# A change to a kernel

A Trainium2 kernel in raw Bass. Each change is traced through the code before it is run; then its result is given, and at the end why.

## The inputs

The reference program's inputs, by name, type and shape:

~~~text
x: float32 [1250, 512]
src: int32 [20000]
dst: int32 [20000]
edge_attr_4: float32 [20000, 4]
edge_attr_8: float32 [20000, 8]
L0_gnn_Wq: float32 [512, 512]
L0_gnn_Wk: float32 [512, 512]
L0_gnn_Wv: float32 [512, 512]
L0_gnn_Wo: float32 [512, 512]
L0_gnn_ln1_g: float32 [512]
L0_gnn_ln1_b: float32 [512]
L0_gnn_ln2_g: float32 [512]
L0_gnn_ln2_b: float32 [512]
L0_gnn_W1: float32 [512, 256]
L0_gnn_b1: float32 [256]
L0_gnn_W2: float32 [256, 512]
L0_gnn_b2: float32 [512]
L0_ffn_gate_w: float32 [8, 512]
L0_ffn_gate_b: float32 [8]
L0_ffn_w1: float32 [8, 512, 2048]
L0_ffn_b1: float32 [8, 2048]
L0_ffn_w2: float32 [8, 2048, 512]
L0_ffn_b2: float32 [8, 512]
L1_gnn_W_up0: float32 [128, 128]
L1_gnn_W_up1: float32 [128, 128]
L1_gnn_W_mlp1: float32 [8, 64]
L1_gnn_W_mlp2: float32 [64, 64]
L1_gnn_W_mlp3: float32 [64, 64]
L1_gnn_W_mlp4: float32 [64, 512]
L1_gnn_W_out0: float32 [256, 128]
L1_gnn_W_out1: float32 [256, 128]
L1_ffn_Wr_sp: float32 [512, 8]
L1_ffn_br_sp: float32 [8]
L1_ffn_Wr_fq: float32 [512, 8]
L1_ffn_br_fq: float32 [8]
L1_ffn_Ws1: float32 [512, 256]
L1_ffn_bs1: float32 [256]
L1_ffn_Ws2: float32 [256, 512]
L1_ffn_bs2: float32 [512]
L1_ffn_W1_sp: float32 [8, 512, 256]
L1_ffn_b1_sp: float32 [8, 256]
L1_ffn_W2_sp: float32 [8, 256, 512]
L1_ffn_b2_sp: float32 [8, 512]
L1_ffn_W1_fq: float32 [8, 512, 256]
L1_ffn_b1_fq: float32 [8, 256]
L1_ffn_W2_fq: float32 [8, 256, 512]
L1_ffn_b2_fq: float32 [8, 512]
~~~

## The kernel

This version passes the check below. Parts that the changes do not touch are left out, as marked.

~~~python
import math
from contextlib import ExitStack
import concourse.bass as bass
from concourse import mybir
F32 = mybir.dt.float32
F16 = mybir.dt.float16
F32R = mybir.dt.float32r
I32 = mybir.dt.int32
U32 = mybir.dt.uint32
ALU = mybir.AluOpType
ACT = mybir.ActivationFunctionType
X_AXIS = mybir.AxisListType.X
NODES, DIM, EDGES = 1250, 512, 20000
P = 125
TILES = NODES // P
# ... lines 16 to 23 stand in the diff
ETAIL = EDGES - EMAIN * LANES
ECOLS = EMAIN + 1
# ... lines 26 to 28 left out
GROUPS = (EDGES + BLOCKS * GROUP) // GROUP
# ... lines 30 to 37 left out
CHUNKS = [(0, 512), (512, 512), (1024, NODES - 1024)]
EXPERTS = 8
CAP0 = int(1.2 * NODES / EXPERTS)
ROWS0 = CAP0 + 1
# ... lines 42 to 44 left out
TILE_PARTS = ((0, P // 8 * 8), (P // 8 * 8, P))
# ... lines 46 to 49 left out
ROWS1 = TT1 * LANES
BANKS = ("sp", "fq")
SILU_2MOM = 1.679177
MUL = 128
# ... lines 54 to 60 left out
def gnn_moe_gnn_moe(nc, I, out):
# ... lines 62 to 66 left out
    def tile_in(stack, side="left"):
        return lambda name, shape, dt=F32: stack.enter_context(nc.sbuf_tensor(fresh(name), shape, dt, side=side))
    def bank_in(stack):
        return lambda name, shape, dt=F32: stack.enter_context(nc.psum_tensor(fresh(name), shape, dt))
    finished = []
    def sems_in(stack):
        def allocate(*names):
            handles = [nc.alloc_semaphore(name=fresh(n)) for n in names]
            stack.callback(finished.extend, handles)
            return handles
        return allocate
# ... lines 78 to 83 left out
    def dram(name, shape, dt=F32):
        return nc.dram_tensor(name, shape, dt, kind="Internal").ap()
    rec_dram = dram("rec_dram", (SLOTS, REC))
# ... lines 87 to 93 stand in the diff
    xin1 = {b: dram("xin1_" + b, (ROWS1, DIM)) for b in BANKS}
    yout1 = {b: dram("yout1_" + b, (ROWS1, DIM)) for b in BANKS}
    with top:
        sb = tile_in(top)
        X = sb("X", [P, TILES, DIM])
        FT = sb("FT", [128, KC, NODES])
        ident = sb("ident", [128, 128])
        ones = sb("ones", [128, 128])
        before = sb("before", [128, 128])
        earlier = sb("earlier", [128, 128])
        zeros = sb("zeros", [128, DIM])
        SLOT = TILES * DIM // 4
        in_x = [X[:].rearrange("p t d -> p (t d)")[:, SLOT * u:SLOT * u + NODES] for u in range(4)]
# ... lines 107 to 110 left out
        def front(KT, V, turnI, spotI, endI):
            with ExitStack() as st:
                sb, pb = tile_in(st), bank_in(st)
                dst_in, src_in, attr_in, x_in = sems_in(st)("dst_in", "src_in", "attr_in", "x_in")
                w_in = sems_in(st)("wq_in", "wk_in", "wv_in")
# ... lines 116 to 118 left out
                scattered = sems_in(st)("recs_scattered0", "recs_scattered1")
                stats_done, root_done, applied, turned, turned_moved = sems_in(st)(
# ... lines 121 to 129 stand in the diff
                a4, a8 = sb("a4", [LANES, ECOLS, 4]), sb("a8", [LANES, ECOLS, 8])
                pos, recs = sb("pos", [LANES, ECOLS], I32), sb("recs", [LANES, ECOLS, REC])
# ... lines 132 to 152 left out
                stats, mv = sb("stats", [P, TILES, 6]), sb("mv", [P, TILES, 2])
                root, rstd = sb("root", [P, TILES]), sb("rstd", [P, TILES])
# ... lines 155 to 169 stand in the diff
                def main_rows(ap):
                    return ap[0:EMAIN * LANES, :].rearrange("(p c) f -> p c f", p=LANES)
                with nc.Block() as block:
                    @block.sync
                    def _(sp):
# ... lines 175 to 190 left out
                        for i, name in enumerate(("L0_gnn_Wq", "L0_gnn_Wk", "L0_gnn_Wv")):
                            sp.dma_start(W[i][:], I[name].rearrange("(k p) n -> p k n", p=128)).then_inc(w_in[i], 16)
                        sp.wait_ge(applied, TILES)
                        for p0, p1 in TILE_PARTS:
                            sp.dma_start(x_dram[p0:p1], X[p0:p1]).then_inc(x_stored, 16)
                        for j in range(KC):
                            sp.wait_ge(moved, (j + 1) * len(CHUNKS))
                            for half in range(2):
# ... lines 199 to 215 stand in the diff
                    @block.gpsimd
                    def _(pool):
# ... lines 218 to 265 left out
                    def _(dve):
# ... lines 267 to 289 left out
                        def total(which):
                            dve.wait_ge(totals, which + 1)
                            step(nc.vector.tensor_reduce(totals_of[which][:], ps[:, TOTALS[which], 0:BLOCKS * WIDE]
                                                         .rearrange("p (b c) -> p b c", c=WIDE), X_AXIS, ALU.add))
                        def norm_x():
# ... lines 295 to 303 left out
                            for t in range(TILES):
                                nc.vector.tensor_scalar(X[:, t, :], X[:, t, :], mv[:, t, 0:1], rstd[:, t:t + 1],
                                                        ALU.subtract, ALU.mult).then_inc(applied, 1)
# ... lines 307 to 349 left out
                        for m in range(KC * len(CHUNKS)):
                            n = KC * len(CHUNKS) + m
                            _, j, c0, cn = jobs[n]
                            dve.wait_ge(upper_moved, 2 * (m + 1))
                            for half in range(2):
                                mine, others = slice(DK * half, DK * (half + 1)), slice(DK * (1 - half), DK * (2 - half))
                                last = nc.vector.tensor_tensor(KT[others, 2 * j + half, c0:c0 + cn], ps[mine, n % 8, 0:cn],
                                                               KT[mine, 2 * j + half, c0:c0 + cn].bitcast(F32), ALU.subtract)
# ... lines 358 to 374 stand in the diff
                        pe.wait_ge(halves_ready, 1)
                        pe.wait_ge(hots_ready, len(EDGE_PARTS))
                        chunks = [(part, c, min(WIDE, c1 - c0 - c)) for part, (c0, c1) in enumerate(EDGE_PARTS) for c in range(0, c1 - c0, WIDE)]
                        chunks.sort(key=lambda chunk: -chunk[2])
                        for which, sums in enumerate((ones16, before16)):
# ... lines 380 to 384 left out
                        for t in range(TILES):
# ... lines 386 to 388 left out
                            for k in range(KC):
                                last = nc.tensor.transpose(ps[:, t % 4, P * k:P * (k + 1)], X[:, t, 128 * k:128 * (k + 1)],
                                                           ident[:P, :P])
# ... lines 392 to 423 stand in the diff
                        nc.scalar.activation(recs[:, :, 4:8], a4[:], ACT.Copy).then_inc(recs_ready, 1)
                        nc.scalar.activation(recs[:, :, 8:16], a8[:], ACT.Copy).then_inc(recs_ready, 1)
                        act.wait_ge(stats_done, 1)
                        nc.scalar.activation(root[:], mv[:, :, 1], ACT.Sqrt, bias=tiny[:P, :]).then_inc(root_done, 1)
                        for t in range(TILES):
                            act.wait_ge(turned, t + 1)
                            nc.scalar.activation(HT[:, :, P * t:P * (t + 1)],
                                                 ps[:, t % 4, 0:KC * P].rearrange("p (k c) -> p k c", k=KC),
                                                 ACT.Copy).then_inc(turned_moved, 1)
                        for n, (which, j, c0, cn) in enumerate(jobs):
                            act.wait_ge(done, n + 1)
                            if which == 0:
                                if j >= 2 and c0 == 0:
# ... lines 437 to 465 stand in the diff
                stats_done, root_done, steps, params, applied = sems_in(st)(
# ... lines 467 to 473 left out
                with nc.Block() as block:
# ... lines 475 to 484 left out
                    def _(dve):
# ... lines 486 to 494 left out
                        if gain is None:
                            for t in range(TILES):
                                nc.vector.tensor_scalar(dst[:, t, :], src[:, t, :], mv[:, t, 0:1], rstd[:, t:t + 1],
                                                        ALU.subtract, ALU.mult).then_inc(applied, 1)
# ... lines 499 to 515 left out
        def turning(stack, src, dst, chunks, ready=None):
            chunks = chunks or [lambda t, k=k: src[:, t, 128 * k:128 * (k + 1)] for k in range(KC)]
            ps = bank_in(stack)("ps", [128, 4, 512])
            turned, moved = sems_in(stack)("turned", "moved")
            n = len(chunks)
            def pe_part(pe):
                for t in range(TILES):
                    if ready is not None:
                        pe.wait_ge(ready, t + 1)
                    if t >= 4:
                        pe.wait_ge(moved, t - 3)
                    for k in range(n):
                        last = nc.tensor.transpose(ps[:, t % 4, P * k:P * (k + 1)], chunks[k](t), ident[:P, :P])
                    last.then_inc(turned, 1)
            def act_part(act):
                for t in range(TILES):
                    act.wait_ge(turned, t + 1)
                    nc.scalar.activation(dst[:, :, P * t:P * (t + 1)],
                                         ps[:, t % 4, 0:n * P].rearrange("p (k c) -> p k c", k=n),
                                         ACT.Copy).then_inc(moved, 1)
            return pe_part, act_part
        def query_tiles(stack):
            sb = tile_in(stack)
            QF = sb("QF", [128, HEADS, P])
            QS = [sb(f"QS{par}", [128, 2, HEADS, 128], F32R) for par in range(2)]
            q_loaded, upper_ready, tiles_scored, tick = sems_in(stack)("q_loaded", "q_upper_ready", "tiles_scored", "query_tick")
            q_split = sems_in(stack)("q_split0", "q_split1")
            def stage(sp, i):
# ... lines 544 to 546 left out
                for half in range(2):
                    sp.dma_start(QF[DK * half:DK * (half + 1)], q_dram[:, :, bass.ds(i * P, P)]).then_inc(q_loaded, 16)
            def split(pool, i, par):
                pool.wait_ge(q_loaded, 32 * (i + 1))
                if not isinstance(i, int):
                    pool.wait_ge(tiles_scored, i - 1)
                    pool.sem_inc(tick, 1)
                nc.gpsimd.tensor_copy(QS[par][:, 0, :, 0:P], QF[:]).then_inc(upper_ready, 1)
                pool.wait_ge(upper_ready, 2 * i + 1)
                nc.gpsimd.tensor_tensor(QS[par][:, 1, :, 0:P], QF[:], QS[par][:, 0, :, 0:P].bitcast(F32),
                                        ALU.subtract).then_inc(upper_ready, 1)
                pool.wait_ge(upper_ready, 2 * i + 2)
                pool.sem_inc(q_split[par], 1)
            return QS, tiles_scored, q_split, stage, split
        def dense_params(stack, space):
# ... lines 562 to 573 left out
            def load(sp):
# ... lines 575 to 581 left out
                sp.dma_start(b2, row(I["L0_gnn_b2"]).broadcast_to([P, DIM])).then_inc(b2_in, 16)
                sp.dma_start(W2, I["L0_gnn_W2"].rearrange("(k p) n -> p k n", p=128)).then_inc(w2_in, 16)
# ... lines 584 to 590 stand in the diff
            SET = 4
            AHEAD, SETS = CRING // SET, GROUPS // SET
            EARLY_ROUNDS = 4
            with ExitStack() as st:
                sb, pb = tile_in(st), bank_in(st)
                RECS = sb("recs_in", [128, ETILES, REC])
# ... lines 597 to 608 left out
                ps = pb("ps", [128, REGIONS * REGION])
# ... lines 610 to 615 left out
                with nc.Block() as block:
                    @block.sync
                    def _(sp):
                        for part, (c0, c1) in enumerate(PARTS_OF_RECS):
                            sp.dma_start(RECS[:, c0:c1, :], rec_dram.rearrange("(p c) w -> p c w", p=128)[:, c0:c1, :]
# ... lines 621 to 627 stand in the diff
                        nc.gpsimd.iota(keys_by_tile[:], pattern=[[1, 2 * HALFB], [0, SET]], base=0, channel_multiplier=0,
                                       allow_small_or_imprecise_dtypes=True)
# ... lines 630 to 638 left out
                    def _(dve):
                        step = Chain(dve, steps)
                        nc.vector.memset(ps[:], 0.0).then_inc(cleared, 1)
# ... lines 642 to 686 left out
                    def _(act):
                        act.wait_ge(numbered, 1)
                        act.sem_inc(evicted, REGIONS)
                        for b in range(BLOCKS):
                            i, half = b // 2, b % 2
# ... lines 692 to 698 left out
                            for odd in range(2):
                                nc.scalar.activation(masks(i)[HALFB * half:HALFB * half + rows, odd:NODES:2],
                                                     ps[HALFB * odd:HALFB * odd + rows, first:first + HALFN], ACT.Ln,
                                                     bias=least[HALFB * odd:HALFB * odd + rows, :], scale=4.0).then_inc(logged, 1)
                            if b + REGIONS < BLOCKS:
# ... lines 704 to 717 stand in the diff
                mx, z, rz = sb("mx", [P, 2, HEADS]), sb("z", [P, 2, HEADS]), sb("rz", [P, HEADS])
# ... lines 719 to 729 stand in the diff
                PAIRS = HEADS // 2
                def two_tiles(r, step, first, last):
                    for par in range(2):
                        for h in range(HEADS):
                            after = 2 * HEADS - 1 - (HEADS * par + h) if last else 2
                            earlier = HEADS * par + h if first else 3
                            step(r, par, h, earlier, after)
                def pairs_before(r, par, h):
                    return HEADS * r + PAIRS * par + (h - 1) // 2 if h % 2 else HEADS * r + PAIRS * par + (h - 2) // 2
# ... lines 739 to 759 stand in the diff
                        split(pool, 1, 1)
                        with pool.Fori(1, TILES // 2) as r:
                            for par in range(2):
                                split(pool, 2 * r + par, par)
                    @block.tensor
                    def _(pe):
                        def scores(n):
                            i, h = n // HEADS, n % HEADS
                            if h == 0:
                                pe.wait_ge(q_split[i % 2], i // 2 + 1)
                            for c0, cn in CHUNKS:
                                for part in range(2):
# ... lines 772 to 778 stand in the diff
                            for s in range(TILES):
                                last = nc.tensor.transpose(turn_ps[:P, 128 * s:128 * s + P],
                                                           place_of[n][:, P * s:P * (s + 1)], ident[:P, :P])
                                if s in (HALF - 1, TILES - 1):
                                    last.then_inc(turned, 1)
# ... lines 784 to 799 left out
                        def step(r, par, h, earlier, after):
                            i = 2 * r + par
                            n = HEADS * i + h
                            if after >= 2 and n + 2 in scored_at:
                                pe.wait_ge(masked, older[n + 2] + 1)
# ... lines 805 to 812 left out
                                    spread_inverse(1 - par, i)
                            if after >= 1:
# ... lines 815 to 821 stand in the diff
                        for r in range(TILES // 2):
                            two_tiles(r, step, r == 0, r == TILES // 2 - 1)
                        pe.wait_ge(copied, 2 * HEADS * TILES)
# ... lines 825 to 828 left out
                    def _(dve):
                        def deepen(i):
                            nc.vector.scalar_tensor_tensor(out=masks(i), in0=masks(i), scalar=2.5e28, in1=masks(i),
                                                           op0=ALU.mult, op1=ALU.min).then_inc(deepened, 1)
                        def mask(n, par, h, pairs):
                            if h == 0:
# ... lines 835 to 842 stand in the diff
                                scale=1.0, scalar=-3e38, op0=ALU.add, op1=ALU.max,
                                accum_out=mx[:, par, h:h + 1]).then_inc(masked, 1)
                            dve.wait_ge(masked, n + 1)
                            nc.vector.tensor_scalar(mx[:, par, h:h + 1], mx[:, par, h:h + 1], -1.0, None,
                                                    ALU.mult).then_inc(shifted, 1)
                        def copy(n, h):
                            dve.wait_ge(turned, 2 * n + 1)
# ... lines 850 to 859 left out
                        def step(r, par, h, earlier, after):
                            i = 2 * r + par
                            n = HEADS * i + h
                            if after >= 2:
                                if second_older.get(n + 2) is not None:
                                    dve.wait_ge(turned, 2 * (second_older[n + 2] + 1))
# ... lines 866 to 890 left out
                    def _(act):
# ... lines 892 to 895 left out
                        def copy(n, h):
                            act.wait_ge(turned, 2 * (n + 1))
                            nc.scalar.activation(PT[:, h % 4, HALF:TILES, :],
                                                 turn_ps[:P, HALF * 128:TILES * 128].rearrange("p (s c) -> p s c", c=128)[:, :, 0:P],
                                                 ACT.Copy).then_inc(copied, 1)
                        def lift(i, par):
                            act.wait_ge(valued, PAIRS * (i + 1))
                            nc.scalar.activation(T[:, :, bass.ds(i * P, P)],
                                                 out_ps[:, par, 0:PAIRS * P].rearrange("p (q c) -> p q c", q=PAIRS),
                                                 ACT.Copy).then_inc(lifted, 1)
# ... lines 906 to 922 left out
        def dense(N, probs, best, bestI, params, edge_work, sync_work, pool_work):
# ... lines 924 to 926 left out
            with ExitStack() as st:
# ... lines 928 to 950 left out
                with nc.Block() as block:
# ... lines 952 to 1056 left out
                    def _(act):
# ... lines 1058 to 1061 left out
                        def back1(t):
# ... lines 1063 to 1065 left out
                            nc.scalar.activation(R1T[:, t % 2], turn_ps[:, 0:KC * P].rearrange("p (k c) -> p k c", k=KC),
                                                 ACT.Copy).then_inc(moved1, 1)
# ... lines 1068 to 1202 left out
        def edge_inputs(stack):
            sb = tile_in(stack)
            RECS = sb("RECS_mlp", [128, ETILES, REC])
# ... lines 1206 to 1215 left out
            def load(sp):
                sp.dma_start(RECS[:], rec_dram.rearrange("(p c) w -> p c w", p=128)).then_inc(loaded, 16)
                sp.wait_ge(blank, 1)
                for tile in range(8):
                    half = tile % 2
# ... lines 1221 to 1242 left out
        def edge_layers(stack, inputs, banks):
            RECS, W, done, out, fT, h1 = inputs
# ... lines 1245 to 1249 left out
            def where(step):
                r, rest = divmod(step, 8)
                stage, x = divmod(rest, 2)
# ... lines 1253 to 1255 left out
            def on_pe(pe, step):
                r, stage, x, batch, cols = where(step)
# ... lines 1258 to 1273 left out
            def on_act(act, step):
                r, stage, x, batch, cols = where(step)
# ... lines 1276 to 1294 left out
        def place_choices(N, best, bestI, weight, slot_in, slot_out, sync_work, load_rows, edges):
            with ExitStack() as st:
                sb, pb = tile_in(st), bank_in(st)
                steps, numbered, w8_ready, turned, first_out, second_out, compared, ranked = sems_in(st)(
# ... lines 1299 to 1308 left out
                (zeroed,) = sems_in(st)("zeroed")
# ... lines 1310 to 1316 left out
                ps = pb("ps", [128, 2, 2048])
# ... lines 1318 to 1469 left out
        def fill_zeros(sp, target, zeroed):
            n, rest = divmod(target.shape[0], 128)
            sp.dma_start(target[0:128 * n, :].rearrange("(n p) d -> p n d", p=128),
                         zeros[:].unsqueeze(1).to_broadcast([128, n, DIM])).then_inc(zeroed, 16)
            if rest:
                sp.dma_start(target[128 * n:128 * n + rest, :], zeros[:rest, :]).then_inc(zeroed, 16)
            return 16 * (2 if rest else 1)
# ... lines 1477 to 1669 left out
        def send_rows(stack, picks, turn_ps, up_ps):
# ... lines 1671 to 1676 left out
            W = sb("Wup", [128, 2, MUL])
# ... lines 1678 to 1682 left out
            jobs = [(t, *pick) for t in range(TILES) for pick in picks]
# ... lines 1684 to 1779 left out
        def messages(MSG, picks):
# ... lines 1781 to 1784 left out
            OHY, SUMS, LAG = 4, 4, 2
            with ExitStack() as st:
                sb, pb = tile_in(st), bank_in(st)
                RECS = sb("RECS", [128, ETILES, REC])
# ... lines 1789 to 1819 left out
                with nc.Block() as block:
# ... lines 1821 to 1855 left out
                    def _(pe):
# ... lines 1857 to 1865 left out
                        def sum_tile(t):
                            first, last_of = t % EPP == 0, t % EPP == EPP - 1
                            bank, ohs, pr = t % SUMS, ohy[:, t % OHY], prod[:, t % SUMS]
# ... lines 1869 to 1982 left out
        def tail(MSG, N, top_of, slots, expertI, load_bank, load_biases):
# ... lines 1984 to 1986 left out
            with ExitStack() as st:
# ... lines 1988 to 1998 left out
                W = sb("Wout", [128, 4, MUL])
# ... lines 2000 to 2017 left out
                jobs = [(m, c0, cn) for c0, cn in CHUNKS for m in range(2)]
                PLACE = 2
                with nc.Block() as block:
# ... lines 2021 to 2055 left out
                    def _(pe):
# ... lines 2057 to 2101 left out
                        def lift(n):
                            m, c0, cn = jobs[n]
# ... lines 2104 to 2274 left out
        def bank_weights(stack, bank, up=None):
# ... lines 2276 to 2306 left out
        def experts1(expertI, first, space, N_rows, slots_of_second, biases, picks, result):
# ... lines 2308 to 2311 left out
            with ExitStack() as st:
# ... lines 2313 to 2336 left out
                with nc.Block() as block:
# ... lines 2338 to 2340 left out
                    def _(sp):
                        def rows_of(n):
# ... lines 2343 to 2347 left out
                            sp.dma_start(xe[n % RING][:], xin1[BANKS[n // TT1]][rows, :]).then_inc(rows_in[n % RING], 16)
# ... lines 2349 to 2363 left out
                        for t in range(TILES):
                            sp.wait_ge(added, TILES + t + 1)
                            for p0, p1 in TILE_PARTS:
                                sp.dma_start(result[P * t + p0:P * t + p1, :], X[p0:p1, t, :]).then_inc(result_stored, 16)
# ... lines 2368 to 2373 left out
                    def _(pool):
# ... lines 2375 to 2378 left out
                        for n in range(N):
# ... lines 2380 to 2384 left out
                            pool.dma_start(yout1[BANKS[n // TT1]][rows, :], ye[n % STORES]).then_inc(stored[n % STORES], 16)
# ... lines 2386 to 2397 left out
                    def _(pe):
# ... lines 2399 to 2406 left out
                        def up(n):
                            W, _, loaded = resident[n // TT1]
# ... lines 2409 to 2427 left out
                        def down(n):
                            W = resident[n // TT1][1]
# ... lines 2430 to 2449 left out
                    def _(act):
                        def x_back(n):
# ... lines 2452 to 2454 left out
                            nc.scalar.activation(xT[:, n % 2, :, :], turn_ps[:, n % 2, :].rearrange("p (k n) -> p k n", k=KC),
                                                 ACT.Copy).then_inc(x_moved, 1)
                        x_back(0)
                        for s in range(N + 1):
                            if s + 1 < N:
                                x_back(s + 1)
                            if s >= 1:
# ... lines 2462 to 2464 left out
                                nc.scalar.activation(hidT[:, (s - 1) % 2], back_ps[:, (s - 1) % 2, 0:FF1].rearrange(
                                    "p (m n) -> p m n", m=FC), ACT.Copy).then_inc(hid_moved, 1)
# ... lines 2467 to 2500 left out
        with ExitStack() as attention:
            sb1 = tile_in(attention)
            KT, V = sb1("KT", [128, HEADS, NODES], F32R), sb1("V", [P, TILES, DIM])
            turnI, spotI = sb1("turnI", [128, GROUPS + 1], I32), sb1("spotI", [128, GROUPS], I32)
            endI = sb1("endI", [128, BLOCKS], I32)
            front(KT, V, turnI, spotI, endI)
            recycle()
            early_masks = tile_in(first_params, side="right")("early_masks", [128, EARLY, NODES])
            late_masks = sb1("late_masks", [P, TILES - EARLY, NODES])
            def masks(i):
# ... lines 2511 to 2525 stand in the diff
            weight = sb1("weight", [P, TILES, 2])
# ... lines 2527 to 2572 left out
~~~

## The check

Each version is built for the chip and then run in the instruction-level simulator with its race detector on. The run must end, and the outputs must be finite and agree with the reference within bounds. A version can fail by a data race, a semaphore race, a deadlock, NaN or inf, wrong values, a read of memory that it has not written, or a refusal by the build. The simulator fills memory that was never written with NaN and refuses most reads of bytes that still belong to an earlier tile.

## Change 1, to the kernel above

~~~diff
--- before.py
+++ after.py
@@ -16,8 +16,8 @@
 KC = DIM // 128
 HEADS, DK = 8, 64
 EARLY = 6
-RAW_TILES, RAW_HEADS = 8, 4
-RAWS = RAW_TILES * RAW_HEADS
+RAW_TILES, RAW_HEADS, RESIDENT = 9, 5, 4
+RAWS = RAW_HEADS * (RAW_TILES - 1) + RESIDENT
 LANES, EPP = 128, 1
 HALFB, BLOCKS, REGIONS, REGION, CRING = 64, 2 * TILES, 4, 1024, 12
 EMAIN = EDGES // LANES
@@ -87,7 +87,7 @@
     h3_dram = dram("h3_dram", (128, 512 * ECHUNKS))
     q_dram = dram("q_dram", (DK, HEADS, NODES))
     up_dram = dram("up_dram", (NODES, DIM))
-    raw_dram = dram("raw_dram", (RAWS - RAW_HEADS, P, NODES))
+    raw_dram = dram("raw_dram", (RAWS - RESIDENT, P, NODES))
     x_dram = dram("x_dram", (P, TILES, DIM))
     xin0 = dram("xin0", (EXPERTS * ROWS0 + 2 * NODES, DIM))
     yout0 = dram("yout0", (EXPERTS * ROWS0, DIM))
@@ -121,9 +121,10 @@
                     "ln_stats", "ln_root", "ln_applied", "x_turned", "turned_moved")
                 done, moved, upper_moved, v_moved = sems_in(st)(
                     "product_done", "product_moved", "upper_moved", "values_moved")
+                (v_done,) = sems_in(st)("values_done")
                 q_stored = sems_in(st)("queries_stored0", "queries_stored1")
                 x_stored, upper_split, q_split, raw_scored = sems_in(st)("x_stored", "upper_split", "queries_split", "raw_scored")
-                q_back = sems_in(st)(*[f"queries_back{u}" for u in range(4)])
+                q_back = sems_in(st)(*[f"queries_back{u}" for u in range(3)])
                 raw_moved = sems_in(st)("raw_moved_by_act", "raw_moved_by_dve")
                 raw_stored = sems_in(st)(*[f"raw_stored{u}" for u in range(4)])
                 srcI, dstI = sb("srcI", [LANES, ECOLS], I32), sb("dstI", [LANES, ECOLS], I32)
@@ -155,15 +156,21 @@
                 HT, QT = FT, sb("QT", [128, 2, NODES])
                 with ExitStack() as projecting:
                     W = [tile_in(projecting)(f"Wqkv{i}", [128, KC, DIM]) for i in range(3)]
-                QS = [sb(f"QS{u}", [128, 2, RAW_HEADS, P], F32R) for u in range(4)]
+                QS = [sb(f"QS{u}", [128, 2, RAW_HEADS, P], F32R) for u in range(3)]
                 ps = pb("ps", [128, 8, 512])
                 TOTALS = (6, 7)
                 raw_ps = [ps[:P, 3 * r:3 * r + 3, :].rearrange("p b n -> p (b n)") for r in range(2)]
                 QF = [QT[:].rearrange("p j n -> p (j n)")[:, RAW_HEADS * P * u:RAW_HEADS * P * (u + 1)]
-                      .rearrange("p (h c) -> p h c", h=RAW_HEADS) for u in range(4)]
+                      .rearrange("p (h c) -> p h c", h=RAW_HEADS) for u in range(3)]
                 PACED = 2 * BATCH
                 jobs = [(which, j, c0, cn) for which in range(2) for j in range(KC) for c0, cn in CHUNKS]
-                jobs += [(2, t, 0, DIM) for t in range(TILES)]
+                AHEAD_V = 2
+                def value_bank(t):
+                    return t if t < AHEAD_V else 6 + t % 2
+                def raw_head(m):
+                    return ((0, 2, 3, 4, 6) if m < RAWS - RESIDENT else (0, 2, 4, 6))[m % RAW_HEADS]
+                def raw_field(m):
+                    return (0, 2, 4, 6, 3).index(raw_head(m))
                 QK = 2 * KC * len(CHUNKS)
                 def main_part(ap):
                     return ap[0:EMAIN * LANES].rearrange("(p c) -> p c", p=LANES)
@@ -199,17 +206,22 @@
                                 sp.dma_start(q_dram[:, 2 * j + half, :], QT[DK * half:DK * (half + 1), j % 2, :]).then_inc(q_stored[j % 2], 16)
                         for b in range(2):
                             sp.wait_ge(q_stored[b], 16 * KC)
-                        for k in range(RAW_TILES):
-                            i = (k + 1) % RAW_TILES
-                            if k >= 4:
-                                sp.wait_ge(q_split, k - 3)
+                        def fetch_queries(k):
+                            tile = (k + 1) % RAW_TILES
+                            if k >= 3:
+                                sp.wait_ge(q_split, k - 2)
                             for half in range(2):
-                                sp.dma_start(QF[k % 4][DK * half:DK * (half + 1)], q_dram[:, 1:HEADS:2, P * i:P * (i + 1)]
-                                             ).then_inc(q_back[k % 4], 16)
-                        for n in range(RAWS - 4):
-                            sp.wait_ge(raw_moved[n % 2], n // 2 + 1)
+                                mine = slice(DK * half, DK * (half + 1))
+                                sp.dma_start(QF[k % 3][mine, 0:4], q_dram[:, 0:HEADS:2, P * tile:P * (tile + 1)]).then_inc(q_back[k % 3], 16)
+                                sp.dma_start(QF[k % 3][mine, 4:5], q_dram[:, 3:4, P * tile:P * (tile + 1)]).then_inc(q_back[k % 3], 16)
+                        for k in range(6):
+                            fetch_queries(k)
+                        for m in range(RAWS - RESIDENT):
+                            if m in (7, 12, 17):
+                                fetch_queries(6 + (m - 7) // 5)
+                            sp.wait_ge(raw_moved[m % 2], m // 2 + 1)
                             for p0, p1 in TILE_PARTS:
-                                sp.dma_start(raw_dram[n, p0:p1, :], in_x[n % 4][p0:p1]).then_inc(raw_stored[n % 4], 16)
+                                sp.dma_start(raw_dram[m, p0:p1, :], in_x[m % 4][p0:p1]).then_inc(raw_stored[m % 4], 16)
                         sp.wait_ge(x_stored, 32)
                         for u in range(4):
                             sp.wait_ge(raw_stored[u], 32 * (RAWS // 4 - 1))
@@ -358,17 +370,18 @@
                             last.then_inc(moved, 1)
                         def split_lower(k):
                             dve.wait_ge(upper_split, k + 1)
-                            nc.vector.tensor_tensor(QS[k % 4][:, 1], QF[k % 4], QS[k % 4][:, 0].bitcast(F32), ALU.subtract
+                            nc.vector.tensor_tensor(QS[k % 3][:, 1], QF[k % 3], QS[k % 3][:, 0].bitcast(F32), ALU.subtract
                                                     ).then_inc(q_split, 1)
-                        for k in range(4):
+                        for k in range(3):
                             split_lower(k)
-                        for n in range(1, RAWS, 2):
-                            dve.wait_ge(raw_scored, n + 1)
-                            if n >= 4:
-                                dve.wait_ge(raw_stored[n % 4], 32 * (n // 4))
-                            nc.vector.tensor_copy(in_x[n % 4], raw_ps[1][:, 0:NODES]).then_inc(raw_moved[1], 1)
-                            if n % 4 == 1 and 4 <= n // 4 + 3 < RAW_TILES:
-                                split_lower(n // 4 + 3)
+                        dve.wait_ge(x_stored, 32)
+                        for m in range(1, RAWS, 2):
+                            dve.wait_ge(raw_scored, m + 1)
+                            if m >= 4:
+                                dve.wait_ge(raw_stored[m % 4], 32 * (m // 4))
+                            nc.vector.tensor_copy(in_x[m % 4], raw_ps[1][:, 0:NODES]).then_inc(raw_moved[1], 1)
+                            if m in (7, 11, 17, 21, 27, 31):
+                                split_lower(m // 5 + 2)
                     @block.tensor
                     def _(pe):
                         pe.wait_ge(consts, 2)
@@ -392,32 +405,40 @@
                             last.then_inc(turned, 1)
                         pe.wait_ge(turned_moved, TILES)
                         for n, (which, j, c0, cn) in enumerate(jobs):
-                            if n in (0, QK // 2, QK):
+                            if n in (0, QK // 2):
                                 pe.wait_ge(w_in[which], 16)
                             if n >= 8:
-                                pe.wait_ge(moved, min(n - 7, QK))
-                            if n >= QK + 8:
-                                pe.wait_ge(v_moved, n - 7 - QK)
+                                pe.wait_ge(moved, n - 7)
                             for k in range(KC):
-                                if which < 2:
-                                    last = nc.tensor.matmul(ps[:, n % 8, 0:cn], W[which][:, k, 128 * j:128 * (j + 1)],
-                                                            HT[:, k, c0:c0 + cn], start=k == 0, stop=k == KC - 1)
-                                else:
-                                    last = nc.tensor.matmul(ps[:P, n % 8, :], HT[:, k, P * j:P * (j + 1)],
-                                                            W[2][:, k, :], start=k == 0, stop=k == KC - 1)
+                                last = nc.tensor.matmul(ps[:, n % 8, 0:cn], W[which][:, k, 128 * j:128 * (j + 1)],
+                                                        HT[:, k, c0:c0 + cn], start=k == 0, stop=k == KC - 1)
                             last.then_inc(done, 1)
+                        def project_values(t):
+                            for k in range(KC):
+                                last = nc.tensor.matmul(ps[:P, value_bank(t), :], HT[:, k, P * t:P * (t + 1)], W[2][:, k, :],
+                                                        start=k == 0, stop=k == KC - 1)
+                            last.then_inc(v_done, 1)
+                        pe.wait_ge(w_in[2], 16)
+                        pe.wait_ge(moved, QK - 8 + AHEAD_V)
+                        for t in range(AHEAD_V):
+                            project_values(t)
                         pe.wait_ge(moved, QK)
-                        pe.wait_ge(v_moved, TILES)
-                        for n in range(RAWS):
-                            k, h = n // RAW_HEADS, n % RAW_HEADS
+                        pe.wait_ge(v_moved, AHEAD_V)
+                        for m in range(RAWS):
+                            k = m // RAW_HEADS
                             pe.wait_ge(q_split, k + 1)
-                            if n >= 2:
-                                pe.wait_ge(raw_moved[n % 2], n // 2)
+                            if m >= 2:
+                                pe.wait_ge(raw_moved[m % 2], m // 2)
                             for c0, cn in CHUNKS:
                                 for part in range(2):
-                                    last = nc.tensor.matmul(raw_ps[n % 2][:, c0:c0 + cn], QS[k % 4][:, part, h, :],
-                                                            KT[:, 2 * h + 1, c0:c0 + cn], start=part == 0, stop=part == 1)
+                                    last = nc.tensor.matmul(raw_ps[m % 2][:, c0:c0 + cn], QS[k % 3][:, part, raw_field(m), :],
+                                                            KT[:, raw_head(m), c0:c0 + cn], start=part == 0, stop=part == 1)
                             last.then_inc(raw_scored, 1)
+                            t = m // 4 + AHEAD_V
+                            if m % 4 == 3 and t < TILES:
+                                if t >= AHEAD_V + 2:
+                                    pe.wait_ge(v_moved, t - 1)
+                                project_values(t)
                     @block.scalar
                     def _(act):
                         act.wait_ge(attr_in, 64)
@@ -437,29 +458,35 @@
                                     act.wait_ge(q_stored[j % 2], 32 * (j // 2))
                                 nc.scalar.activation(QT[:, j % 2, c0:c0 + cn], ps[:, n % 8, 0:cn], ACT.Copy,
                                                      scale=1.0 / math.sqrt(DK)).then_inc(moved, 1)
-                            elif which == 1:
+                            else:
                                 for half in range(2):
                                     mine = slice(DK * half, DK * (half + 1))
                                     nc.scalar.activation(KT[mine, 2 * j + half, c0:c0 + cn], ps[mine, n % 8, 0:cn], ACT.Copy
                                                          ).then_inc(upper_moved, 1)
-                            else:
-                                nc.scalar.activation(V[:, j, :], ps[:P, n % 8, :], ACT.Copy).then_inc(v_moved, 1)
+                        def move_values(t):
+                            act.wait_ge(v_done, t + 1)
+                            nc.scalar.activation(V[:, t, :], ps[:P, value_bank(t), :], ACT.Copy).then_inc(v_moved, 1)
                         def split_upper(k):
-                            act.wait_ge(q_back[k % 4], 32 * (k // 4 + 1))
-                            if k >= 4:
-                                act.wait_ge(raw_scored, RAW_HEADS * (k - 3))
-                            nc.scalar.activation(QS[k % 4][:, 0], QF[k % 4], ACT.Copy).then_inc(upper_split, 1)
+                            act.wait_ge(q_back[k % 3], 64 * (k // 3 + 1))
+                            if k >= 3:
+                                act.wait_ge(raw_scored, RAW_HEADS * (k - 2))
+                            nc.scalar.activation(QS[k % 3][:, 0], QF[k % 3], ACT.Copy).then_inc(upper_split, 1)
                         act.wait_ge(done, QK)
-                        for k in range(4):
-                            split_upper(k)
+                        split_upper(0)
+                        for t in range(AHEAD_V):
+                            move_values(t)
+                        split_upper(1)
+                        split_upper(2)
                         act.wait_ge(x_stored, 32)
-                        for n in range(0, RAWS, 2):
-                            act.wait_ge(raw_scored, n + 1)
-                            if n >= 4:
-                                act.wait_ge(raw_stored[n % 4], 32 * (n // 4))
-                            nc.scalar.activation(in_x[n % 4], raw_ps[0][:, 0:NODES], ACT.Copy).then_inc(raw_moved[0], 1)
-                            if n % 4 == 0 and 4 <= n // 4 + 3 < RAW_TILES:
-                                split_upper(n // 4 + 3)
+                        for m in range(0, RAWS, 2):
+                            act.wait_ge(raw_scored, m + 1)
+                            if m >= 4:
+                                act.wait_ge(raw_stored[m % 4], 32 * (m // 4))
+                            nc.scalar.activation(in_x[m % 4], raw_ps[0][:, 0:NODES], ACT.Copy).then_inc(raw_moved[0], 1)
+                            if m % 4 == 0 and m >= 4 and m // 4 - 1 + AHEAD_V < TILES:
+                                move_values(m // 4 - 1 + AHEAD_V)
+                            if m in (6, 10, 16, 20, 26, 30):
+                                split_upper(m // 5 + 2)
         def layer_norm(src, dst, gain=None, shift=None, add_to=None, turned_to=None, chunks=None, pool_work=None):
             with ExitStack() as st:
                 sb = tile_in(st)
@@ -584,7 +611,7 @@
                 sp.dma_start(g2, row(I["L0_gnn_ln2_g"]).broadcast_to([P, DIM])).then_inc(ln2_in, 16)
                 sp.dma_start(s2, row(I["L0_gnn_ln2_b"]).broadcast_to([P, DIM])).then_inc(ln2_in, 16)
             return sems, (Wo, W1, W2, g1, s1, g2, s2, b2, braw, Wraw, biasB), load
-        def count_edges(masks, stage, split, turnI, spotI, endI, fill_rows):
+        def count_edges(masks, stage, split, turnI, spotI, endI):
             HALFN = NODES // 2
             WIDEN = 626
             PARTS = [(0, 512), (512, HALFN - 512)]
@@ -621,7 +648,6 @@
                                          ).then_inc(loaded[part], 16)
                         sp.wait_ge(loaded[1], 16)
                         stage(sp, 0)
-                        fill_rows(sp)
                     @block.gpsimd
                     def _(pool):
                         nc.gpsimd.memset(least[:], 2.0 ** -60)
@@ -704,14 +730,14 @@
                                 act.wait_ge(logged, 2 * (b + 1))
                                 nc.scalar.activation(ps[:, first:first + HALFN], zeros[:, 0:1].to_broadcast([128, HALFN]),
                                                      ACT.Copy).then_inc(evicted, 1)
-        def attend(KT, V, masks, T, QS, tiles_scored, q_split, stage, split, load_params, rows_filled):
+        def attend(KT, V, masks, T, QS, tiles_scored, q_split, stage, split, load_params):
             with ExitStack() as st:
                 sb, pb = tile_in(st), bank_in(st)
                 scored, masked, shifted, probs_ready, turned, copied, valued, inverse, normed, tick = sems_in(st)(
                     "scored", "masked", "shifted", "probs_ready", "probs_turned", "turned_copied",
                     "pair_valued", "inverse_steps", "tile_normed", "tick")
                 spread, lifted, deepened = sems_in(st)("inverse_spread", "values_lifted", "mask_deepened")
-                (x_back,) = sems_in(st)("x_back")
+                zeroed, x_back = sems_in(st)("rows_zeroed", "x_back")
                 raw_in = sems_in(st)(*[f"raw_in{u}" for u in range(4)])
                 S = sb("S", [P, 2, NODES])
                 PT = sb("PT", [P, 4, TILES, P])
@@ -719,11 +745,14 @@
                 rz_wide, has = sb("rz_wide", [P, HEADS, DK]), sb("has", [P, 1])
                 score_ps, turn_ps, out_ps = pb("score_ps", [128, 1536]), pb("turn_ps", [128, 1536]), pb("out_ps", [128, 2, 512])
                 HALF = 4
-                MIXED = RAW_TILES * HEADS
-                steps_of = range(TILES * HEADS)
-                fresh_steps = [n for n in steps_of if n >= MIXED or n % 2 == 0]
+                raw_steps = [HEADS * i + h for i in range(RAW_TILES) for h in ((0, 2, 3, 4, 6) if i else (0, 2, 4, 6))]
+                fresh_steps = [n for n in range(TILES * HEADS) if n not in raw_steps]
+                raw_number = {n: j for j, n in enumerate(raw_steps)}
                 place_of = {n: S[:, q % 2, :] for q, n in enumerate(fresh_steps)}
-                place_of |= {2 * j + 1: in_x[j % 4] for j in range(RAWS)}
+                place_of |= {n: in_x[j % 4] for j, n in enumerate(raw_steps)}
+                last_fresh = [max(n for n in fresh_steps if n // HEADS == i) for i in range(TILES)]
+                zero_rows = [xin0[r:min(r + 512, EXPERTS * ROWS0), :] for r in range(0, EXPERTS * ROWS0, 512)]
+                zero_rows += [xin1[bank][r:min(r + 512, ROWS1), :] for bank in BANKS for r in range(0, ROWS1, 512)]
                 older = {n: [None, *fresh_steps][q] for q, n in enumerate(fresh_steps)}
                 second_older = {n: [None, None, *fresh_steps][q] for q, n in enumerate(fresh_steps)}
                 scored_at = {n: q + 1 for q, n in enumerate(fresh_steps)}
@@ -739,21 +768,24 @@
                 with nc.Block() as block:
                     @block.sync
                     def _(sp):
+                        zeros_in = 0
                         stage(sp, 1)
-                        for i in range(TILES):
-                            if 2 <= i + 1 < TILES:
+                        for i in range(1, TILES):
+                            if i + 1 < TILES:
                                 stage(sp, i + 1)
-                            if 1 <= i < RAW_TILES:
-                                for j in range(RAW_HEADS * i, RAW_HEADS * (i + 1)):
-                                    sp.wait_ge(turned, 2 * (2 * (j - 4) + 2))
-                                    for p0, p1 in TILE_PARTS:
-                                        sp.dma_start(in_x[j % 4][p0:p1], raw_dram[j - 4, p0:p1, :]).then_inc(raw_in[j % 4], 16)
-                        sp.wait_ge(turned, 2 * MIXED)
+                            for j in range(RESIDENT + RAW_HEADS * (i - 1), min(RESIDENT + RAW_HEADS * i, RAWS)):
+                                sp.wait_ge(turned, 2 * (raw_steps[j - 4] + 1))
+                                for p0, p1 in TILE_PARTS:
+                                    sp.dma_start(in_x[j % 4][p0:p1], raw_dram[j - RESIDENT, p0:p1, :]).then_inc(raw_in[j % 4], 16)
+                                if j % 2 == 0 and j // 2 - 2 < len(zero_rows):
+                                    zeros_in += fill_zeros(sp, zero_rows[j // 2 - 2], zeroed)
+                            if i == EARLY + 1:
+                                sp.wait_ge(masked, HEADS * EARLY)
+                                load_params(sp)
+                        sp.wait_ge(turned, 2 * (raw_steps[-1] + 1))
                         for p0, p1 in TILE_PARTS:
                             sp.dma_start(X[p0:p1], x_dram[p0:p1]).then_inc(x_back, 16)
-                        sp.wait_ge(masked, HEADS * EARLY)
-                        load_params(sp)
-                        rows_filled(sp)
+                        sp.wait_ge(zeroed, zeros_in)
                         sp.wait_ge(x_back, 32)
                     @block.gpsimd
                     def _(pool):
@@ -772,7 +804,7 @@
                                     last = nc.tensor.matmul(score_ps[:P, c0:c0 + cn], QS[i % 2][:, part, h, 0:P],
                                                             KT[:, h, c0:c0 + cn], start=part == 0, stop=part == 1)
                             last.then_inc(scored, 1)
-                            if h == (HEADS - 2 if i < RAW_TILES else HEADS - 1):
+                            if n == last_fresh[i]:
                                 pe.wait_ge(scored, scored_at[n])
                                 pe.sem_inc(tiles_scored, 1)
                         def turn(n):
@@ -815,7 +847,7 @@
                                 pe.wait_ge(copied, 2 * (n + 1))
                                 pe.wait_ge(probs_ready, n + 2)
                                 turn(n + 1)
-                        scores(0)
+                        scores(1)
                         pe.sem_inc(normed, 1)
                         pe.wait_ge(probs_ready, 1)
                         turn(0)
@@ -835,8 +867,8 @@
                                 dve.wait_ge(deepened, 2 * pairs - 1 + par)
                             if n in scored_at:
                                 dve.wait_ge(scored, scored_at[n])
-                            elif n >= 2 * RAW_HEADS:
-                                dve.wait_ge(raw_in[n // 2 % 4], 32 * (n // (2 * RAW_HEADS)))
+                            elif raw_number[n] >= RESIDENT:
+                                dve.wait_ge(raw_in[raw_number[n] % 4], 32 * (raw_number[n] // 4))
                             nc.vector.tensor_tensor_reduce(
                                 out=place_of[n], in0=score_ps[:P, 0:NODES] if n in scored_at else place_of[n],
                                 in1=masks(2 * pairs - 2 + par),
@@ -2511,15 +2543,8 @@
                 return early_masks[:P, i, :] if i < EARLY else late_masks[:, i - EARLY, :]
             *params, load_params = dense_params(first_params, early_masks)
             QS, tiles_scored, q_split, stage, split = query_tiles(attention)
-            (zeroed,) = sems_in(attention)("rows_zeroed")
-            zero_rows = [xin0[0:EXPERTS * ROWS0, :], *[xin1[bank] for bank in BANKS]]
-            def fill_rows(sp):
-                for target in zero_rows:
-                    fill_zeros(sp, target, zeroed)
-            def rows_filled(sp):
-                sp.wait_ge(zeroed, sum(16 * (2 if target.shape[0] % 128 else 1) for target in zero_rows))
-            count_edges(masks, stage, split, turnI, spotI, endI, fill_rows)
-            attend(KT, V, masks, FT, QS, tiles_scored, q_split, stage, split, load_params, rows_filled)
+            count_edges(masks, stage, split, turnI, spotI, endI)
+            attend(KT, V, masks, FT, QS, tiles_scored, q_split, stage, split, load_params)
         with ExitStack() as moe:
             sb1 = tile_in(moe)
             best, bestI = sb1("best", [P, TILES, 8]), sb1("bestI", [P, TILES, 8], U32)
~~~

### Trace

1. Diff in order.
- Constants: RAW_TILES 9, RAW_HEADS 5, RESIDENT 4, so RAWS = 5·8+4 = 44. `raw_dram` has 40 slabs.
- Front buffers: `v_done` added, three `q_back`, three QS and QF, V jobs taken out of `jobs`, and `value_bank`, `raw_head`, `raw_field` added.
- Front SP: `fetch_queries`, four DMAs per tile, interleaved with raw stores.
- Front DVE and PE: new split points, an `x_stored` wait, `project_values` in banks 0, 1, 6, 7.
- Front ACT: `move_values`, new split points.
- `count_edges` loses `fill_rows`; `attend` gets `zeroed`.
- `attend` tables: `raw_steps`, `raw_number`, `last_fresh`, `zero_rows`.
- `attend` SP: new load order, zero fills in the loop, earlier `load_params`.
- `attend` PE: `last_fresh[i]`, `scores(1)` at the start. DVE: `raw_in` by `raw_number`.
- Caller: arguments dropped.

2. Space and aliasing. QS is 3·(2·5·125·4) = 15000 bytes, formerly 16000. It is allocated after `projecting` closes, over W[0] and W[1] (16384 bytes), short of W[2], which later value matmuls still read. QF reaches 3·625 = 1875 of QT's 2500 elements. ACT writes QS only after `act.wait_ge(done, QK)`, so W[0] and W[1] have been read. This holds.

3. Do the value banks collide? `pe.wait_ge(moved, QK - 8 + AHEAD_V)` is 18: twelve ACT moves and DVE's first six, so jobs 16 and 17 (banks 0 and 1) are evacuated. Raw m=0 uses banks 0-2 after `moved` 24 and `v_moved` 2. Value t=2 goes to bank 6 after m=3, t=3 to bank 7 after m=7, and t=4 to bank 6 after m=11 with `v_moved` ≥ 3. ACT moves t=2 at m=4 and t=9 at m=32. Raw banks are 0-2 and 3-5. The Trainium skill's PSUM page makes any two engines in one bank and quadrant a collision; these waits keep them apart.

4. Can the query ring hang? Each fetch adds 4·16 = 64, matching `64 * (k // 3 + 1)`. Fetches 0-5 need only `q_split` 3, which comes from splits before any raw copy. Fetch 6 stands before SP's m=7 and needs `q_split` 4, from DVE after m=7; that needs raw m=3 stored and ACT's split after m=6, needing m=2 stored, both earlier on SP. Fetch 7 at m=12 needs DVE's m=11, with m=7 stored. Fetch 8 at m=17 needs `q_split` 6, after DVE's own m=17, which needs `raw_stored[1]` 128, that is m=1, 5, 9, 13: stored. ACT's m=16 needs m=12: stored. PE's m=40 needs `q_split` 9, given by DVE at m=31. There is no cycle. Fetch 3 is issued after `q_split` 1, so its increments cannot meet the wait for fetch 0.

5. Raw stores and head numbers. m=0 is tile 1 head 0, stored in slab 0; in `attend`, j=4 is n=8 and loads slab 0. m=40 is tile 0 head 0, left in `in_x[0]`, and j=0 uses it. For m%5=2 the head is 3 and the field 4, filled by `QF[k % 3][mine, 4:5]`. DVE's m=43 waits 320, ten stores of m=3..39. The numbers agree, and `dve.wait_ge(x_stored, 32)` guards X before it is overwritten.

6. Zero rows. 8·188 = 1504 gives pieces 512, 512, 480; the last is n=3, rest 96. Even j from 4 to 42 gives 20 fill places. The piece count for `xin1` depends on TT1, whose line is left out; 20 suffices if TT1 ≤ 32. `sp.wait_ge(zeroed, zeros_in)` collects every fill issued.

7. The `attend` loads. Iteration i=1 loads j=4..8, waiting for turns of 0, 2, 4, 6, 8; i=8 loads 39..43; i=9 none. Load j=8 needs turn(8) at PE step 7, for which tile 1 was staged earlier. j=13 needs turn(16), with tile 2 staged at i=1. DVE waits `raw_in[j % 4]` at 32·(j//4): j=4 is 32, j=43 is 320. `load_params` comes after `masked` 48, so tiles 0-5 have been masked; its lines 575 to 581 are left out.

8. The new fresh steps on PE. Tile 0 has heads 1, 3, 5, 7; tiles 1-8 have 1, 5, 7; tile 9 has all. `scores(1)` starts, and the guard `n + 2 in scored_at` admits 3 at step 1 and 9 at step 7. The score bank is guarded by `older[n + 2] + 1`. The completion tick moved to `n == last_fresh[i]`, so Pool may overwrite QS in order. The question is whether the opposite direction, Pool's write before PE's read, is still ordered.

9. Inside `scores`, printed and outside every hunk:
`if h == 0: pe.wait_ge(q_split[i % 2], i // 2 + 1)`.
The old fresh heads were 0, 2, 4, 6, so the first score of each tile took this wait. Now head 0 of tiles 0-8 is raw and never enters `scores`. n=9 has h=1, n=17 has h=1, and n=65 has h=1: no wait. Only n=72 has h=0 and waits.

10. Does another path order them? Tile 1's QS[1] is written by `split(pool, 1, 1)` in this block, after SP's `stage(sp, 1)`. PE reaches `scores(9)` at step 7 having waited on `masked` ≥ 8 and on probabilities up to step 7. Those masks use scores of tile 0 and resident raw heads 0, 2, 4, 6, none of which passes through Pool or SP. Tile 2: `scores(17)` waits `masked` ≥ 16, covering raw loads up to j=8, issued before `stage(sp, 3)`; those cannot show `split(2)` complete. Pool reports completion through `pool.sem_inc(q_split[par], 1)`, which PE does not read here. The Trainium skill's overview says engines run independently and synchronise only through semaphores, so Pool's writes of QS and PE's reads of it are unordered. In tile 0 the location of `split(0)` is left out, possibly the previous block, so the case rests on tiles 1-8.

11. Weighing. The front ring, banks and raw numbering close. The missing `q_split` wait is met on every schedule as an unordered write and read of QS[1], first at `scores(9)`. Stale or NaN scores could follow where timing is bad, but the detector needs no bad timing. A left-out PE line with its own wait on `q_split` would be an escape, and nothing printed suggests one. The forecast is a data race between Pool's query split and PE's score matmul.

Verdict before the run: it fails with a data race (chance of passing: 5 in 100).

### Result

The version failed with a data race.

~~~text
RaceCondition: Single-core race (core 0)
READ(QS1_2) without proper synchronization with prior op WRITE(QS1_2) which is Pool instruction #189, but this READ is only synchronized with Pool instructions through #188.
Prior Instruction I-5415 :  PL TensorCopy wait:S[q_loaded]>=64 out=[dt.float32r@QS1_2_set:[[2048, 128], [128, 8], [1, 125]]] in=[dt.float32@QF_set:[[1000, 128], [1, 1000]]]  update:S[q_upper_ready]++1
Current Instruction I-5649 :  PE Matmult wait:S[masked]>=8 out=[dt.float32@score_ps_set:[[1536, 125], [1, 512]]] in=[dt.float32r@KT_set+1250:[[10000, 128], [1, 512]], dt.float32r@QS1_2_set+128:[[2048, 128], [1, 125]]] start_tensor_calc=True stop_tensor_calc=False tile_size=(128, 128) tile_position=(0, 0) 
~~~

## Trying a fix

Step 9 found it: the Pool copy with `q_loaded` >= 64 is `split(pool, 1, 1)`, and the PE read at `QS1_2` +128, `KT` +1250 is head 1 in `scores(9)`. Its `masked` >= 8 orders no Pool write. Each tile's first fresh head needs the `q_split` wait.

~~~diff
--- before.py
+++ after.py
@@ -798,5 +798,5 @@
                         def scores(n):
                             i, h = n // HEADS, n % HEADS
-                            if h == 0:
+                            if h == (1 if i < RAW_TILES else 0):
                                 pe.wait_ge(q_split[i % 2], i // 2 + 1)
                             for c0, cn in CHUNKS:
~~~

Head 1 of tiles 0-8 and head 0 of tile 9 now wait before any read of their `QS`. `split(i)` needs `i - 1` scored tiles, so `scores(17)` waits only on tile 0, and its queries are staged at i=1; later tiles follow likewise, without a cycle. The left-out lines of `stage` and `load_params`, and later blocks the race kept from running, remain the risk. Chance of passing: 85 in 100.

The patched version passed the check.

The run confirms that the moved wait closes the race and that the check passes to its end; the patched version was not run on a chip. It cures the fault and gives up no part of the change.

Two wordings go too far. "orders no Pool write" holds for `split(1)`'s writes; with Pool's earlier instructions the message has PE ordered, by this wait or by another. "waits only on tile 0" fits `split(2)`'s `tiles_scored` wait; `scores(17)` itself also waits for `masked` 16.

## Why change 1 failed

The rule is that of the Trainium skill's overview: engines synchronise only through semaphores. Before the change, `n % 2 == 0` made head 0 fresh in tiles 0 to 7, and all heads were fresh in tiles 8 and 9, so each tile's first `scores` call met `if h == 0:`. A chip could be harmed too, as PE could read QS before the split lands; whether timing ever allows it is not run.

The trace in hindsight. Steps 8 and 9 decided the case, and hold on this point: the fresh heads moved, and the guard inside `scores` did not. Step 9's "The old fresh heads were 0, 2, 4, 6" is true of tiles 0 to 7 only. Step 10 then named the pair that the message prints.

Step 5's "For m%5=2 the head is 3" holds only below m=40: at m=42 `raw_head` gives 4. Step 10's "none of which passes through Pool" is too wide, as tile 0's scores read what `split(0)` wrote; what they do not pass through is `split(1)`.

The trace left the place of `split(0)` open. The message has PE ordered with Pool through #188, the instruction before the copy, so a `split(0)` issued earlier on Pool was ordered. For tiles 2 onward the message settles nothing, since it stops at tile 1. The space for `zero_rows` in step 6 rests on `TT1`, whose line is left out; the patched version keeps that loop and passes. It also keeps the front ring, value banks and raw numbering. No second fault showed.

To carry over. When a change alters which loop steps call a helper, check each wait inside it that is guarded by a fixed index, such as `h == 0`, and list for each tile which call still takes it.
